# A change to a kernel

A Trainium2 kernel in raw Bass. Each change is traced through the code before it is run; then its result is given, and at the end why.

## The inputs

From the reference program:

~~~python
kernel_name = 'mk_conv_preact_d2_conv_nchw128_67c502'
_drawn_inputs = setup_inputs
def setup_inputs(seed: int = 0):
    np.random.seed(seed)
    _w = jnp.asarray
    def _rec_inputs():
        import jax
        import jax.numpy as jnp
        _gk = jax.random.key(seed)
        x = -0.000125 + 0.9999 * jax.random.normal(jax.random.fold_in(_gk, 1), (16, 128, 128, 128), jnp.float32)
        return x
    x = _rec_inputs()
    def _L0_conv_setup():
        import jax, jax.numpy as jnp
        import numpy as np
        key = jax.random.key(seed)
        k1, k2 = jax.random.split(key)
        x = jax.random.normal(k1, (16, 128, 128, 128), dtype=jnp.float32)
        weight = jax.random.normal(k2, (128, 128, 3, 3), dtype=jnp.float32)
        return {'x': x, 'weight': weight}
    _L0_conv_all = _L0_conv_setup()
    _L0_conv_in = {k: v for k, v in _L0_conv_all.items() if k in ('weight', )}
    del _L0_conv_all
    def _L1_conv_setup():
        import jax, jax.numpy as jnp
        import numpy as np
        key = jax.random.key(seed)
        k1, k2 = jax.random.split(key)
        z_e = jax.random.normal(k1, (32, 128, 64, 64), dtype=jnp.float32)
        embedding = jax.random.normal(k2, (512, 128), dtype=jnp.float32)
        return {'z_e': z_e, 'embedding': embedding}
    _L1_conv_all = _L1_conv_setup()
    _L1_conv_in = {k: v for k, v in _L1_conv_all.items() if k in ('embedding', )}
    del _L1_conv_all
    return {
        "x": x,
        "L0_conv_weight": _L0_conv_in["weight"],
        "L1_conv_embedding": _L1_conv_in["embedding"],
    }
def setup_inputs(seed=0):
    import zlib
    import numpy as np
    out = dict(_drawn_inputs(seed))
    spreads = {}
    factors = {}
    for name, (base, spread) in spreads.items():
        noise = np.random.default_rng([zlib.crc32(name.encode()), seed]).standard_normal(out[name].shape)
        drawn = base * np.exp(spread * noise) if base else spread * noise
        out[name] = jnp.asarray(drawn.astype(out[name].dtype))
    for name, factor in factors.items():
        out[name] = (out[name] * factor).astype(out[name].dtype)
    return out
~~~

## The kernel

This version passes the check below. Parts that the changes do not touch are left out, as marked.

~~~python
from contextlib import ExitStack
import numpy as np
import concourse.bass as bass
from concourse import mybir
F32 = mybir.dt.float32
F16 = mybir.dt.float16
I32 = mybir.dt.int32
U32 = mybir.dt.uint32
ALU = mybir.AluOpType
ACT = mybir.ActivationFunctionType
AX = mybir.AxisListType
P = 128
IMGS, H, W = 16, 128, 128
CODES = 512
BLOCKS = CODES // P
TAPS = 9
SEGS = 4
KW = 3
PROW = 2
COUPLES = 2 * PROW
ROWS = 4
CH = ROWS * W
TILES = CH // P
CPI = H // ROWS
PPI = CPI // 2
PAIRS = IMGS * PPI
HALO = 2
GROUP = 4
EPS = 1e-5
L_STAT = PPI + 1
L_LOAD = L_STAT + 1
L_VQZ = PPI + 1
L_VQ = L_VQZ + 1
L_OUT = L_VQ + 1
RING = L_LOAD + L_VQ + 2
ZS = 64.0
WS = 256.0
C_ID, C_GRP, C_CODE = 0, P, 2 * P
C_ALL = 2 * P + BLOCKS
def constants():
    c = np.zeros((P, C_ALL), np.float32)
    c[:, C_ID:C_ID + P] = np.eye(P)
    c[:, C_GRP:C_GRP + P] = np.kron(np.eye(P // GROUP), np.full((GROUP, GROUP), 1.0 / GROUP))
    c[:, C_CODE:C_CODE + BLOCKS] = np.arange(P)[:, None] + P * np.arange(BLOCKS)[None, :]
    return c
def walk(eng, pair, gn):
    def span(lo, hi, on):
        with eng.Fori(lo, hi) as t:
            pair(t, on)
    front = {"stats1"}
    conv = {"stats1", "convz", "conv", "end"}
    full = conv | {"vqz", "vq", "idx0", "idx1", "out0", "out1"}
    pair(-L_STAT, front)
    with eng.Fori(1, L_STAT - 1) as i:
        pair(i - L_STAT, front)
    gn(1, 0, -1)
    pair(-1, {"stats1", "convz"}, first=True)
    pair(0, conv - {"end"})
    pair(1, conv)
    span(2, 15, conv)
    gn(1, 1, 15)
    pair(15, conv, first=True)
    pair(16, conv)
    gn(2, 0, 17)
    pair(17, conv | {"vqz"})
    pair(18, conv | {"vqz", "vq", "idx1"})
    pair(19, full)
    span(20, 31, full)
    with eng.Fori(1, IMGS - 2) as j:
        gn(1, j + 1, PPI * j + 15)
        pair(PPI * j + 15, full, first=True)
        pair(PPI * j + 16, full)
        gn(2, j, PPI * j + 17)
        with eng.Fori(PPI * j + 17, PPI * j + 31) as t:
            pair(t, full)
    late = full - {"stats1"}
    j = IMGS - 2
    gn(1, j + 1, PPI * j + 15)
    pair(PPI * j + 15, late, first=True)
    pair(PPI * j + 16, late)
    gn(2, j, PPI * j + 17)
    span(PPI * j + 17, PPI * j + 31, late)
    pair(PAIRS - 1, late - {"convz"})
    tail = {"vqz", "vq", "idx0", "idx1", "out0", "out1"}
    pair(PAIRS, tail | {"end"})
    gn(2, IMGS - 1, PAIRS + 1)
    span(PAIRS + 1, PAIRS + L_VQZ, tail)
    pair(PAIRS + L_VQZ, tail - {"vqz"})
    pair(PAIRS + L_VQ, {"idx0", "out0", "out1"})
def program(nc, x, weight, embedding, const, out):
    ctx = ExitStack()
    with ctx:
        def sb(name, shape, dt=F32):
            return ctx.enter_context(nc.sbuf_tensor(name, shape, dt))
        def pb(name, shape, dt=F32):
            return ctx.enter_context(nc.psum_tensor(name, shape, dt))
        def sem(name):
            return ctx.enter_context(nc.semaphore(name))
# ... lines 99 to 106 left out
        t32 = [sb(f"t32{k}", [P, COUPLES, W + HALO]) for k in range(2)]
        th = sb("th", [P, 2, SEGS, COUPLES, W + HALO], F16)
        m1 = sb("m1", [P, COUPLES, W])
# ... lines 110 to 118 left out
        stat = [None, sb("stat1", [P, 2, PPI, 1]), sb("stat2", [P, 2, PPI, 1])]
        neg_shift = [None, sb("neg_shift1", [P, 1]), sb("neg_shift2", [P, 1])]
        next_shift = sb("next_shift", [P, 1])
        gn_ab = [None, sb("gn_ab1", [P, 2]), sb("gn_ab2", [P, 2])]
        gt = sb("gt", [P, 16])
        small = sb("small", [P, 16])
        conv_scale = small[:, 0:1]
        code_scale = small[:, 1:2]
# ... lines 127 to 146 left out
        ps_code = pb("ps_code", [P, CH])
        ps_gn = ps_idx
# ... lines 149 to 151 left out
        stat_done = [None, sem("stat1_done"), sem("stat2_done")]
        zb_done = sem("zb_done")
        t32_done = sem("t32_done")
        thi_done = sem("thi_done")
        th_done = sem("th_done")
        seg_done = sem("seg_done")
        m1_done = sem("m1_done")
        xm_done = sem("xm_done")
        x1_done = sem("x1_done")
        shift_done = sem("shift_done")
        z32v_done = sem("z32v_done")
# ... lines 163 to 169 left out
        row_done = sem("row_done")
        onehot_done = sem("onehot_done")
        code_done = sem("code_done")
        out_done = sem("out_done")
        gn_dve = sem("gn_dve")
        gn_pe = sem("gn_pe")
        gn_act = sem("gn_act")
        gn_ready = [None, sem("gn_ready1"), sem("gn_ready2")]
        in_const, in_w, in_e = sem("in_const"), sem("in_w"), sem("in_e")
        su_dve = sem("su_dve")
        su_pe = sem("su_pe")
        su_pool = sem("su_pool")
        GN_DVE = 16
        GN_MEANS, GN_DIST, GN_VAR = 5, 8, 9
        xv = x.rearrange("b c (k h r) w -> c b k h (r w)", h=2, r=ROWS)
        ov = out.rearrange("b c (k h r) w -> c b k h (r w)", h=2, r=ROWS)
        def pixels(pair):
            return ring[:, pair % RING, :, :, :].rearrange("p c e w -> p (c e w)")
        def slot(pair, h):
            return pixels(pair)[:, h * CH:(h + 1) * CH]
        def rows(pair, e):
            return ring[:, pair % RING, :, e, :]
        d = [zb[:, 2 * (i // 2):2 * (i // 2) + 2 * COUPLES, :].rearrange(
            "p (k e) w -> p k e w", e=2)[:, :, i % 2, :] for i in range(4)]
        seg_input = [(d[1], d[2], ALU.add), (d[2], d[1], ALU.subtract),
                     (d[0], d[2], ALU.subtract), (d[1], d[3], ALU.subtract)]
        def couples(ps):
            return ps[:, :].rearrange("p (k w) -> p k w", w=W)
        def gn_turn(k, m):
            if isinstance(m, int) and (k, m) in ((1, 0), (2, IMGS - 1)):
                return 0 if k == 1 else 2 * m + 1
            return 2 * m - 1 if k == 1 else 2 * m + 2
        def hold(eng, s, value):
            if not isinstance(value, int):
                value = eng.to_reg(value)
                eng.wait_ge(in_const, 16)
            eng.wait_ge(s, value)
        block = ctx.enter_context(nc.Block())
        @block.sync
        def _(sp):
            sp.dma_start(cst[:, :], const).then_inc(in_const, 16)
            sp.dma_start(w_nat.rearrange("p a b -> p (a b)"),
                         weight.rearrange("o c i j -> o (c i j)")).then_inc(in_w, 16)
            sp.dma_start(e_nat, embedding.rearrange("(b k) c -> k b c", k=P)).then_inc(in_e, 16)
            def load(p, h):
                if not (isinstance(p, int) and p == 0):
                    sp.wait_ge(loaded[h], 16 * p)
                sp.dma_start(slot(p, h), xv[:, p // PPI, p % PPI, h, :]).then_inc(loaded[h], 16)
            def store(p, h):
                values = 2 * p + h + 1, 16 * p
                if not isinstance(p, int):
                    values = [sp.to_reg(n) for n in values]
                sp.wait_ge(out_done, values[0])
                if not (isinstance(p, int) and p == 0):
                    sp.wait_ge(stored[h], values[1])
                sp.dma_start(ov[:, p // PPI, p % PPI, h, :], slot(p, h)).then_inc(stored[h], 16)
            for p in range(L_LOAD - L_STAT):
                for h in range(2):
                    load(p, h)
            def pair(t, on, first=False):
                for h in range(2):
                    if "stats1" in on and not (isinstance(t, int) and t + L_LOAD >= PAIRS):
                        if "reuse" in on:
                            sp.wait_ge(stored[h], 16 * (t + L_LOAD - RING + 1))
                        load(t + L_LOAD, h)
                    if f"out{h}" in on:
                        store(t - L_OUT, h)
            walk_loads(sp, pair, lambda: sp.wait_ge(su_dve, SU_DONE))
            for h in range(2):
                sp.wait_ge(stored[h], 16 * PAIRS)
        @block.scalar
        def _(act):
            def gn(k, m, t):
                turn = gn_turn(k, m)
                hold(act, gn_dve, GN_DVE * turn + GN_VAR)
                nc.scalar.activation(gt[:, 6:7], gt[:, 5:6], ACT.Sqrt).then_inc(gn_act, 1)
            def shift1(p):
                hold(act, loaded[0], 16 * (p + 1))
                nc.scalar.mul(neg_shift[1][:, :], pixels(p)[:, 0:1], -1.0).then_inc(shift_done, 1)
                hold(act, shift_done, p // PPI + 1)
            def stats(k, p, last):
                for k0, p0 in last:
                    hold(act, stat_done[k0], 2 * (p0 + 1))
                for n, func in enumerate((ACT.Identity, ACT.Square)):
                    nc.scalar.activation(junk[n][:, :], pixels(p), func, bias=neg_shift[k][:, :],
                                         accum_out=stat[k][:, n, p % PPI, :]
                                         ).then_inc(stat_done[k], 1)
            def row(t, h):
                if f"idx{h}" in row.on:
                    w = 2 * (t - L_VQ) + h - 1
                    hold(act, idx_spread, w + 1)
                    if not (isinstance(t, int) and w < 2):
                        hold(act, onehot_done, w - 1)
                    nc.scalar.copy(idx_row[1 - h][:, :], ps_idx[:, :]).then_inc(row_done, 1)
# ... lines 264 to 286 left out
            def hi(t, s):
                n = SEGS * (t + 1) + s
                hold(act, t32_done, n + 1)
                if not (isinstance(t, int) and t < 0):
                    hold(act, seg_done, n - SEGS + 1)
                nc.scalar.copy(th[:, 0, s, :, :], t32[s % 2][:, :, :]).then_inc(thi_done, 1)
            def z_vq(t, h):
                c = 2 * (t - L_VQZ) + h
                hold(act, gn_ready[2], (t - L_VQZ) // PPI + 1)
                if not (isinstance(t, int) and c < 2):
                    hold(act, zv_done, c - 1)
                nc.scalar.activation(z32v[h][:, :], slot(t - L_VQZ, h), ACT.Identity,
                                     bias=gn_ab[2][:, 1:2], scale=gn_ab[2][:, 0:1]
                                     ).then_inc(z32v_done, 1)
            def hi_vq(t, h):
                c = 2 * (t - L_VQZ) + h
                if not (isinstance(t, int) and c < 2):
                    hold(act, score_done, TILES * (c - 1))
                hold(act, z32v_done, c + 1)
                nc.scalar.copy(zv[h][:, 0, :], z32v[h][:, :]).then_inc(zhv_done, 1)
            def pair(t, on, first=False):
                row.on = on
                if "convz" in on:
                    z_halo(t, first)
                if "convz" in on:
                    z_rows(t, first)
                row(t, 0)
                if "conv" in on:
                    hold(act, seg_done, SEGS * t + 1)
                    if not (isinstance(t, int) and t < 1):
                        hold(act, xm_done, 2 * t)
                    nc.scalar.mul(m1[:, :, :], couples(ps_m[0]), conv_scale).then_inc(m1_done, 1)
                if "convz" in on:
                    hi(t, 0)
                if "end" in on:
                    hold(act, x1_done, 4 * t)
                    if "vqz" in on:
                        hold(act, gn_ready[2], (t - 1) // PPI)
                    stats(2, t - 1, [(1, t - 1 + L_STAT)] if "stats1" in on
                          else [(1, PAIRS - 1), (2, t - 2)])
                if "vqz" in on:
                    z_vq(t, 0)
                if "convz" in on:
                    hi(t, 1)
                if "vqz" in on:
                    hi_vq(t, 0)
                row(t, 1)
                if "convz" in on:
                    hi(t, 2)
                if "stats1" in on:
                    p = t + L_STAT
                    if first:
                        shift1(p)
                    for h in range(2):
                        hold(act, loaded[h], 16 * (p + 1))
                    stats(1, p, [(2, t - 1)] if "end" in on else
                          [] if isinstance(p, int) and p == 0 else [(1, p - 1)])
                if "vqz" in on:
                    z_vq(t, 1)
                    hi_vq(t, 1)
                if "convz" in on:
                    hi(t, 3)
            shift1(0)
            walk(act, pair, gn)
        @block.gpsimd
        def _(pool):
            pool.wait_ge(su_dve, SU_EMAX)
            nc.gpsimd.partition_all_reduce(small[:, 9:10], small[:, 8:9], P,
                                           bass.bass_isa.ReduceOp.max).then_inc(su_pool, 1)
            def transform(t, s):
                p = t + 1
                if s == 0:
                    hold(pool, zb_done, 3 * (p + 1))
                n = SEGS * p + s
                if not (isinstance(n, int) and n < 2):
                    hold(pool, th_done, n - 1)
                a, b, op = seg_input[s]
                nc.gpsimd.tensor_tensor(t32[s % 2][:, :, :], a, b, op).then_inc(t32_done, 1)
            def lo(t, s):
                hold(pool, thi_done, SEGS * (t + 1) + s + 1)
                nc.gpsimd.tensor_tensor(th[:, 1, s, :, :], t32[s % 2][:, :, :], th[:, 0, s, :, :],
                                        ALU.subtract).then_inc(th_done, 1)
            def lo_vq(t, h):
                hold(pool, zhv_done, 2 * (t - L_VQZ) + h + 1)
                nc.gpsimd.tensor_tensor(zv[h][:, 1, :], z32v[h][:, :], zv[h][:, 0, :],
                                        ALU.subtract).then_inc(zv_done, 1)
            def pair(t, on, first=False):
                if "convz" in on:
                    transform(t, 0)
                    transform(t, 1)
                    lo(t, 0)
                if "conv" in on:
                    hold(pool, m1_done, t + 1)
                    for e in range(2):
                        nc.gpsimd.tensor_tensor(rows(t, e), rows(t, e), m1[:, :, :],
                                                ALU.add).then_inc(xm_done, 1)
                if "convz" in on:
                    transform(t, 2)
                    lo(t, 1)
                if "vqz" in on:
                    lo_vq(t, 0)
                if "convz" in on:
                    transform(t, 3)
                    lo(t, 2)
                if "vqz" in on:
                    lo_vq(t, 1)
                if "convz" in on:
                    lo(t, 3)
            walk(pool, pair, lambda k, m, t: None)
        @block.tensor
        def _(pe):
            pe.wait_ge(su_dve, SU_SPLIT)
            n = 0
            for tap in range(SEGS * KW):
                for part, src in enumerate((w_hi, w_lo)):
                    if n >= 2:
                        pe.wait_ge(su_dve, SU_SPLIT + n - 1)
                    nc.tensor.transpose(ps_t16[n % 2], src[:, tap, :],
                                        id16[:, :]).then_inc(su_pe, 1)
# ... lines 406 to 415 left out
            mm.then_inc(su_pe, 1)
            pe.wait_ge(su_dve, SU_DONE)
            gn_read = []
            def gn(k, m, t):
                turn = gn_turn(k, m)
                grp = cst[:, C_GRP:C_GRP + P]
                pe.wait_ge(gn_dve, GN_DVE * turn + GN_MEANS)
                if not (isinstance(t, int) and t <= L_VQ):
                    pe.wait_ge(row_done, 2 * (t - L_VQ) - 1)
                nc.tensor.matmul(ps_gn[:, 0:2], grp, gt[:, 0:2], start=True, stop=True).then_inc(gn_pe, 1)
                pe.wait_ge(gn_dve, GN_DVE * turn + GN_DIST)
                nc.tensor.matmul(ps_gn[:, 2:3], grp, gt[:, 4:5], start=True, stop=True).then_inc(gn_pe, 1)
                gn_read[:] = [GN_DVE * turn + GN_VAR]
            products = [(j, wp, zp) for j in range(KW) for wp, zp in ((0, 0), (1, 0), (0, 1))]
            def segment(t, s, part):
                if part == 0:
                    pe.wait_ge(th_done, SEGS * t + s + 1)
                    if not (isinstance(t, int) and t < 1):
                        if s == 0:
                            pe.wait_ge(m1_done, t)
                        else:
                            pe.wait_ge(x1_done, 4 * (t - 1) + s + 1)
# ... lines 438 to 441 left out
                                          start=(n == 0), stop=(n == len(products) - 1))
                if part:
                    mm.then_inc(seg_done, 1)
            def pair(t, on, first=False):
                for h in range(2):
                    v = 2 * (t - L_VQ) + h
                    w = v - 1
                    for q in range(TILES):
                        if "vq" in on:
                            if q == 0:
                                pe.wait_ge(zv_done, v + 1)
                            if not (isinstance(t, int) and TILES * v + q < 2):
                                pe.wait_ge(best_done, TILES * v + q - 1)
                            tile = slice(q * P, (q + 1) * P)
                            ps = ps_score[q % 2][:, :]
                            nc.tensor.matmul(ps, zv[h][:, 0, tile], eT[:, 0, :], start=True, stop=False)
                            nc.tensor.matmul(ps, zv[h][:, 0, tile], eT[:, 1, :], start=False, stop=False)
                            nc.tensor.matmul(ps, zv[h][:, 1, tile], eT[:, 0, :],
                                             start=False, stop=True).then_inc(score_done, 1)
                        if "conv" in on:
                            segment(t, 2 * h + q // 2, q % 2)
                        if f"out{h}" in on and q == 0:
                            y = w - 1
                            pe.wait_ge(onehot_done, y + 1)
                            if not (isinstance(t, int) and y < 1):
                                pe.wait_ge(out_done, y)
                            for b in range(BLOCKS):
                                for part in range(2):
                                    mm = nc.tensor.matmul(
                                        ps_code[:, :], eR[:, part, b, :], onehot[:, b, :],
                                        start=(b == 0 and part == 0),
                                        stop=(b == BLOCKS - 1 and part == 1))
                            mm.then_inc(code_done, 1)
                        if f"idx{h}" in on and q == 1:
                            pe.wait_ge(idx_done, w + 1)
                            if gn_read:
                                pe.wait_ge(gn_dve, gn_read.pop())
                            if not (isinstance(t, int) and w < 1):
                                pe.wait_ge(row_done, w)
                            for r in range(TILES):
                                mm = nc.tensor.matmul(ps_idx[:, r * P:(r + 1) * P],
                                                      idx16[1 - h][:, r:r + 1].to_broadcast([P, P]),
                                                      id16[:, :], start=True, stop=True)
                            mm.then_inc(idx_spread, 1)
            walk(pe, pair, gn)
        @block.vector
        def _(dve):
            v = nc.vector
            steps = [0]
            def link(ins):
                steps[0] += 1
                ins.then_inc(su_dve, 1)
                dve.wait_ge(su_dve, steps[0])
            dve.wait_ge(in_w, 16)
# ... lines 496 to 552 left out
            v.tensor_scalar(code_bias[:, :], ps_score[0][:, :], small[:, 2:3], None,
                            ALU.mult).then_inc(su_dve, 1)
            dve.wait_ge(su_dve, SU_DONE)
            def gn(k, m, t):
                turn = gn_turn(k, m)
                at = [0]
                def link(ins):
                    at[0] += 1
                    ins.then_inc(gn_dve, 1)
                    hold(dve, gn_dve, GN_DVE * turn + at[0])
                hold(dve, stat_done[k], 2 * PPI * (m + 1))
                link(v.tensor_reduce(gt[:, 0:2], stat[k][:, :, :, 0], AX.X, ALU.add))
                link(v.tensor_scalar(gt[:, 0:2], gt[:, 0:2], 1.0 / (H * W), None, ALU.mult))
                link(v.tensor_tensor(gt[:, 2:3], gt[:, 0:1], gt[:, 0:1], ALU.mult))
                link(v.tensor_tensor(gt[:, 1:2], gt[:, 1:2], gt[:, 2:3], ALU.subtract))
                link(v.tensor_tensor(gt[:, 0:1], gt[:, 0:1], neg_shift[k][:, :], ALU.subtract))
                assert at[0] == GN_MEANS
                hold(dve, gn_pe, 2 * turn + 1)
                link(v.tensor_copy(gt[:, 8:10], ps_gn[:, 0:2]))
                link(v.tensor_tensor(gt[:, 3:4], gt[:, 0:1], gt[:, 8:9], ALU.subtract))
                link(v.tensor_tensor(gt[:, 4:5], gt[:, 3:4], gt[:, 3:4], ALU.mult))
                assert at[0] == GN_DIST
                hold(dve, gn_pe, 2 * turn + 2)
                link(v.scalar_tensor_tensor(gt[:, 5:6], ps_gn[:, 2:3], EPS, gt[:, 9:10],
                                            ALU.add, ALU.add))
                assert at[0] == GN_VAR
                hold(dve, gn_act, turn + 1)
                link(v.reciprocal(gt[:, 7:8], gt[:, 6:7]))
                link(v.tensor_tensor(gt[:, 10:11], gt[:, 7:8], gt[:, 7:8], ALU.mult))
                link(v.tensor_tensor(gt[:, 11:12], gt[:, 10:11], gt[:, 5:6], ALU.mult))
                link(v.tensor_scalar(gt[:, 12:13], gt[:, 11:12], -0.5, 1.5, ALU.mult, ALU.add))
                link(v.tensor_tensor(gt[:, 13:14], gt[:, 12:13], gt[:, 7:8], ALU.mult))
                if k == 2:
                    link(v.tensor_copy(neg_shift[2][:, :], next_shift[:, :]))
                else:
                    to = neg_shift[2] if isinstance(m, int) and m == 0 else next_shift
                    link(v.tensor_scalar(to[:, :], gt[:, 0:1], -1.0, None, ALU.mult))
                if not (isinstance(m, int) and m == 0):
                    if k == 1:
                        hold(dve, zb_done, 3 * PPI * m)
                    else:
                        hold(dve, z32v_done, CPI * m)
                link(v.tensor_scalar(gn_ab[k][:, 0:1], gt[:, 13:14], ZS, None, ALU.mult))
                assert at[0] == GN_DVE
                v.scalar_tensor_tensor(gn_ab[k][:, 1:2], gt[:, 8:9], -1.0, gn_ab[k][:, 0:1],
                                       ALU.mult, ALU.mult).then_inc(gn_ready[k], 1)
            def pair(t, on, first=False):
                for h in range(2):
                    c = 2 * (t - L_VQ) + h
                    w = c - 1
                    def top(q):
                        if "vq" not in on:
                            return
                        hold(dve, score_done, TILES * c + q + 1)
                        if not (isinstance(t, int) and TILES * c + q < 2):
                            hold(dve, place_done, TILES * c + q - 1)
                        v.tensor_tensor_reduce(scores[q % 2][:, :], ps_score[q % 2][:, :],
                                               code_bias[:, :], 1.0, -3.0e38, ALU.add, ALU.max,
                                               best[q % 2][:, 0:1]).then_inc(best_done, 1)
                    def find(c, q, h):
                        hold(dve, best_done, TILES * c + q + 1)
                        v.max_index(place[h][:, q, :], best[q % 2][:, :],
                                    scores[q % 2][:, :]).then_inc(place_done, 1)
                    def add(p, s, e, scale, step):
                        if step > 2:
                            hold(dve, x1_done, 4 * p + step - 2)
                        v.scalar_tensor_tensor(rows(p, e), couples(ps_m[s]), scale, rows(p, e),
                                               ALU.mult, ALU.add).then_inc(x1_done, 1)
                    top(0)
                    if f"idx{h}" in on:
                        find(w, TILES - 1, 1 - h)
                    if "end" in on and h == 0:
                        hold(dve, seg_done, SEGS * t)
                        add(t - 1, 3, 1, neg_conv_scale, 4)
                    if "conv" in on and h == 1:
                        hold(dve, seg_done, SEGS * t + 2)
                        hold(dve, xm_done, 2 * (t + 1))
                        add(t, 1, 0, conv_scale, 1)
# ... lines 631 to 636 left out
                    top(1)
                    if "vq" in on:
                        find(c, 0, h)
                    if f"out{h}" in on:
                        hold(dve, code_done, w)
                        y = slot(t - L_OUT, h)
                        v.scalar_tensor_tensor(y, ps_code[:, :], code_scale, y,
                                               ALU.mult, ALU.add).then_inc(out_done, 1)
                    top(2)
                    if "vq" in on:
                        find(c, 1, h)
                    if f"idx{h}" in on:
# ... lines 649 to 651 left out
                        for b in range(BLOCKS):
                            last = v.tensor_scalar(onehot[:, b, :], idx_row[1 - h][:, :],
                                                   cst[:, C_CODE + b:C_CODE + b + 1], None,
                                                   ALU.is_equal)
                        last.then_inc(onehot_done, 1)
                    top(3)
                    if "vq" in on:
                        find(c, 2, h)
                    if "conv" in on and h == 1:
                        hold(dve, seg_done, SEGS * t + 3)
                        add(t, 2, 0, conv_scale, 3)
            walk(dve, pair, gn)
SU_EMAX = 3
SU_SPLIT = 34
SU_DONE = SU_SPLIT + 2 * (SEGS * KW + BLOCKS) + 1
# ... lines 667 to 678 left out
def kernel(x, L0_conv_weight, L1_conv_embedding):
# ... lines 680 to 683 left out
    for name, a in (("x", x), ("weight", L0_conv_weight), ("embedding", L1_conv_embedding),
# ... lines 685 to 687 left out
        args.append(nc.dram_tensor(f"in_{name}", a.shape, mybir.dt.from_np(a.dtype),
                                   kind="ExternalInput").ap())
    args.append(nc.dram_tensor("out_0", x.shape, F32, kind="ExternalOutput").ap())
# ... lines 691 to 694 left out
~~~

## The check

Each version is built for the chip and then run in the instruction-level simulator with its race detector on. The run must end, and the outputs must be finite and agree with the reference within bounds. A version can fail by a data race, a semaphore race, a deadlock, NaN or inf, wrong values, a read of memory that it has not written, or a refusal by the build. The simulator fills memory that was never written with NaN and refuses most reads of bytes that still belong to an earlier tile.

## Change 1, to the kernel above

~~~diff
--- before.py
+++ after.py
@@ -43,50 +43,50 @@
     c[:, C_GRP:C_GRP + P] = np.kron(np.eye(P // GROUP), np.full((GROUP, GROUP), 1.0 / GROUP))
     c[:, C_CODE:C_CODE + BLOCKS] = np.arange(P)[:, None] + P * np.arange(BLOCKS)[None, :]
     return c
-def walk(eng, pair, gn):
+def walk(eng, pair):
     def span(lo, hi, on):
         with eng.Fori(lo, hi) as t:
             pair(t, on)
-    front = {"stats1"}
-    conv = {"stats1", "convz", "conv", "end"}
-    full = conv | {"vqz", "vq", "idx0", "idx1", "out0", "out1"}
+    front = {"stats1", "no_vq"}
+    convz = front | {"convz"}
+    conv = convz | {"conv", "end"}
+    full = conv - {"no_vq"} | {"vqz", "vq", "idx0", "idx1", "out0", "out1"}
     pair(-L_STAT, front)
-    with eng.Fori(1, L_STAT - 1) as i:
+    with eng.Fori(1, L_STAT - 2) as i:
         pair(i - L_STAT, front)
-    gn(1, 0, -1)
-    pair(-1, {"stats1", "convz"}, first=True)
+    pair(-2, front, gn=(1, 0))
+    pair(-1, convz, first=True)
     pair(0, conv - {"end"})
     pair(1, conv)
-    span(2, 15, conv)
-    gn(1, 1, 15)
-    pair(15, conv, first=True)
-    pair(16, conv)
-    gn(2, 0, 17)
-    pair(17, conv | {"vqz"})
-    pair(18, conv | {"vqz", "vq", "idx1"})
-    pair(19, full)
-    span(20, 31, full)
+    span(2, PPI - 2, conv)
+    pair(PPI - 2, conv, gn=(1, 1))
+    pair(PPI - 1, conv, first=True)
+    pair(PPI, conv)
+    pair(PPI + 1, conv | {"vqz"}, gn=(2, 0))
+    pair(PPI + 2, conv - {"no_vq"} | {"vqz", "vq", "idx1"})
+    pair(PPI + 3, full)
+    span(PPI + 4, 2 * PPI - 2, full)
     with eng.Fori(1, IMGS - 2) as j:
-        gn(1, j + 1, PPI * j + 15)
-        pair(PPI * j + 15, full, first=True)
-        pair(PPI * j + 16, full)
-        gn(2, j, PPI * j + 17)
-        with eng.Fori(PPI * j + 17, PPI * j + 31) as t:
+        pair(PPI * j + PPI - 2, full, gn=(1, j + 1))
+        pair(PPI * j + PPI - 1, full, first=True)
+        pair(PPI * j + PPI, full)
+        pair(PPI * j + PPI + 1, full, gn=(2, j))
+        with eng.Fori(PPI * j + PPI + 2, PPI * j + 2 * PPI - 2) as t:
             pair(t, full)
     late = full - {"stats1"}
-    j = IMGS - 2
-    gn(1, j + 1, PPI * j + 15)
-    pair(PPI * j + 15, late, first=True)
-    pair(PPI * j + 16, late)
-    gn(2, j, PPI * j + 17)
-    span(PPI * j + 17, PPI * j + 31, late)
+    last = PAIRS - PPI
+    pair(last - 2, full, gn=(1, IMGS - 1))
+    pair(last - 1, late, first=True)
+    pair(last, late)
+    pair(last + 1, late, gn=(2, IMGS - 2))
+    span(last + 2, PAIRS - 1, late)
     pair(PAIRS - 1, late - {"convz"})
-    tail = {"vqz", "vq", "idx0", "idx1", "out0", "out1"}
+    tail = {"no_conv", "vqz", "vq", "idx0", "idx1", "out0", "out1"}
     pair(PAIRS, tail | {"end"})
-    gn(2, IMGS - 1, PAIRS + 1)
-    span(PAIRS + 1, PAIRS + L_VQZ, tail)
+    pair(PAIRS + 1, tail, gn=(2, IMGS - 1))
+    span(PAIRS + 2, PAIRS + L_VQZ, tail)
     pair(PAIRS + L_VQZ, tail - {"vqz"})
-    pair(PAIRS + L_VQ, {"idx0", "out0", "out1"})
+    pair(PAIRS + L_VQ, {"no_conv", "idx0", "out0", "out1"})
 def program(nc, x, weight, embedding, const, out):
     ctx = ExitStack()
     with ctx:
@@ -170,6 +170,7 @@
         row_done = sem("row_done")
         onehot_done = sem("onehot_done")
         code_done = sem("code_done")
+        code_scaled = sem("code_scaled")
         out_done = sem("out_done")
         gn_dve = sem("gn_dve")
         gn_pe = sem("gn_pe")
@@ -179,8 +180,9 @@
         su_dve = sem("su_dve")
         su_pe = sem("su_pe")
         su_pool = sem("su_pool")
-        GN_DVE = 16
-        GN_MEANS, GN_DIST, GN_VAR = 5, 8, 9
+        GN_DVE = 13
+        GN_MEANS, GN_DIST, GN_VAR = 4, 7, 8
+        NO_CONV = 2 * (PAIRS - L_VQ) - 2
         xv = x.rearrange("b c (k h r) w -> c b k h (r w)", h=2, r=ROWS)
         ov = out.rearrange("b c (k h r) w -> c b k h (r w)", h=2, r=ROWS)
         def pixels(pair):
@@ -199,11 +201,20 @@
             if isinstance(m, int) and (k, m) in ((1, 0), (2, IMGS - 1)):
                 return 0 if k == 1 else 2 * m + 1
             return 2 * m - 1 if k == 1 else 2 * m + 2
+        def gn_half(gn):
+            return None if gn is None else 2 - gn[0]
         def hold(eng, s, value):
             if not isinstance(value, int):
                 value = eng.to_reg(value)
                 eng.wait_ge(in_const, 16)
             eng.wait_ge(s, value)
+        def lo(eng, t, s):
+            hold(eng, thi_done, SEGS * (t + 1) + s + 1)
+            eng.tensor_tensor(th[:, 1, s, :, :], t32[s % 2][:, :, :], th[:, 0, s, :, :],
+                              ALU.subtract).then_inc(th_done, 1)
+        def add_m1(eng, t, e):
+            hold(eng, m1_done, t + 1)
+            eng.tensor_tensor(rows(t, e), rows(t, e), m1[:, :, :], ALU.add).then_inc(xm_done, 1)
         block = ctx.enter_context(nc.Block())
         @block.sync
         def _(sp):
@@ -226,7 +237,7 @@
             for p in range(L_LOAD - L_STAT):
                 for h in range(2):
                     load(p, h)
-            def pair(t, on, first=False):
+            def pair(t, on, first=False, gn=None):
                 for h in range(2):
                     if "stats1" in on and not (isinstance(t, int) and t + L_LOAD >= PAIRS):
                         if "reuse" in on:
@@ -239,10 +250,9 @@
                 sp.wait_ge(stored[h], 16 * PAIRS)
         @block.scalar
         def _(act):
-            def gn(k, m, t):
-                turn = gn_turn(k, m)
-                hold(act, gn_dve, GN_DVE * turn + GN_VAR)
-                nc.scalar.activation(gt[:, 6:7], gt[:, 5:6], ACT.Sqrt).then_inc(gn_act, 1)
+            def gn_root(gn):
+                hold(act, gn_dve, GN_DVE * gn_turn(*gn) + GN_VAR)
+                nc.scalar.activation(gt[:, 11:12], gt[:, 10:11], ACT.Sqrt).then_inc(gn_act, 1)
             def shift1(p):
                 hold(act, loaded[0], 16 * (p + 1))
                 nc.scalar.mul(neg_shift[1][:, :], pixels(p)[:, 0:1], -1.0).then_inc(shift_done, 1)
@@ -304,12 +314,20 @@
                     hold(act, score_done, TILES * (c - 1))
                 hold(act, z32v_done, c + 1)
                 nc.scalar.copy(zv[h][:, 0, :], z32v[h][:, :]).then_inc(zhv_done, 1)
-            def pair(t, on, first=False):
+            def scale_codes(t, h):
+                y = 2 * (t - L_VQ) + h - 2
+                hold(act, code_done, y + 1)
+                hold(act, xm_done, 2 * PAIRS)
+                hold(act, out_done, y)
+                nc.scalar.mul(m1[:, :, :], couples(ps_code), code_scale).then_inc(code_scaled, 1)
+            def pair(t, on, first=False, gn=None):
                 row.on = on
                 if "convz" in on:
                     z_halo(t, first)
                 if "convz" in on:
                     z_rows(t, first)
+                if "no_conv" in on and "out0" in on:
+                    scale_codes(t, 0)
                 row(t, 0)
                 if "conv" in on:
                     hold(act, seg_done, SEGS * t + 1)
@@ -318,36 +336,46 @@
                     nc.scalar.mul(m1[:, :, :], couples(ps_m[0]), conv_scale).then_inc(m1_done, 1)
                 if "convz" in on:
                     hi(t, 0)
-                if "end" in on:
-                    hold(act, x1_done, 4 * t)
-                    if "vqz" in on:
-                        hold(act, gn_ready[2], (t - 1) // PPI)
-                    stats(2, t - 1, [(1, t - 1 + L_STAT)] if "stats1" in on
-                          else [(1, PAIRS - 1), (2, t - 2)])
-                if "vqz" in on:
-                    z_vq(t, 0)
-                if "convz" in on:
-                    hi(t, 1)
-                if "vqz" in on:
-                    hi_vq(t, 0)
-                row(t, 1)
-                if "convz" in on:
-                    hi(t, 2)
                 if "stats1" in on:
                     p = t + L_STAT
                     if first:
                         shift1(p)
                     for h in range(2):
                         hold(act, loaded[h], 16 * (p + 1))
-                    stats(1, p, [(2, t - 1)] if "end" in on else
-                          [] if isinstance(p, int) and p == 0 else [(1, p - 1)])
+                    if "end" in on and not (isinstance(t, int) and t < 2):
+                        before = [(2, t - 2)]
+                    else:
+                        before = [] if isinstance(p, int) and p == 0 else [(1, p - 1)]
+                    stats(1, p, before)
+                if "convz" in on:
+                    hi(t, 1)
+                if "vqz" in on and gn is None:
+                    z_vq(t, 0)
+                    hi_vq(t, 0)
+                if "no_conv" in on and "out1" in on:
+                    scale_codes(t, 1)
+                row(t, 1)
+                if "convz" in on:
+                    hi(t, 2)
+                if gn is not None and gn[0] == 2:
+                    gn_root(gn)
+                if "vqz" in on and gn is not None:
+                    z_vq(t, 0)
+                    hi_vq(t, 0)
+                if "end" in on:
+                    hold(act, x1_done, 4 * t)
+                    if "vqz" in on:
+                        hold(act, gn_ready[2], (t - 1) // PPI)
+                    stats(2, t - 1, [(1, t + L_STAT)] if "stats1" in on else [(2, t - 2)])
                 if "vqz" in on:
                     z_vq(t, 1)
                     hi_vq(t, 1)
                 if "convz" in on:
                     hi(t, 3)
+                if gn is not None and gn[0] == 1:
+                    gn_root(gn)
             shift1(0)
-            walk(act, pair, gn)
+            walk(act, pair)
         @block.gpsimd
         def _(pool):
             pool.wait_ge(su_dve, SU_EMAX)
@@ -362,37 +390,51 @@
                     hold(pool, th_done, n - 1)
                 a, b, op = seg_input[s]
                 nc.gpsimd.tensor_tensor(t32[s % 2][:, :, :], a, b, op).then_inc(t32_done, 1)
-            def lo(t, s):
-                hold(pool, thi_done, SEGS * (t + 1) + s + 1)
-                nc.gpsimd.tensor_tensor(th[:, 1, s, :, :], t32[s % 2][:, :, :], th[:, 0, s, :, :],
-                                        ALU.subtract).then_inc(th_done, 1)
             def lo_vq(t, h):
                 hold(pool, zhv_done, 2 * (t - L_VQZ) + h + 1)
                 nc.gpsimd.tensor_tensor(zv[h][:, 1, :], z32v[h][:, :], zv[h][:, 0, :],
                                         ALU.subtract).then_inc(zv_done, 1)
-            def pair(t, on, first=False):
+            def add_codes(t, h):
+                y = 2 * (t - L_VQ) + h - 2
+                hold(pool, code_scaled, y - NO_CONV + 1)
+                nc.gpsimd.tensor_tensor(slot(t - L_OUT, h), slot(t - L_OUT, h), m1[:, :, :].rearrange(
+                    "p k w -> p (k w)"), ALU.add).then_inc(out_done, 1)
+            def pair(t, on, first=False, gn=None):
+                if "no_vq" in on:
+                    if "convz" in on:
+                        for s in range(SEGS):
+                            transform(t, s)
+                    if "vqz" in on:
+                        for h in range(2):
+                            lo_vq(t, h)
+                    return
+                if "no_conv" in on:
+                    for h in range(2):
+                        if f"out{h}" in on:
+                            add_codes(t, h)
+                        if "vqz" in on:
+                            lo_vq(t, h)
+                    return
                 if "convz" in on:
                     transform(t, 0)
                     transform(t, 1)
-                    lo(t, 0)
+                    lo(pool, t, 0)
                 if "conv" in on:
-                    hold(pool, m1_done, t + 1)
                     for e in range(2):
-                        nc.gpsimd.tensor_tensor(rows(t, e), rows(t, e), m1[:, :, :],
-                                                ALU.add).then_inc(xm_done, 1)
+                        add_m1(pool, t, e)
                 if "convz" in on:
                     transform(t, 2)
-                    lo(t, 1)
+                    lo(pool, t, 1)
                 if "vqz" in on:
                     lo_vq(t, 0)
                 if "convz" in on:
                     transform(t, 3)
-                    lo(t, 2)
+                    lo(pool, t, 2)
                 if "vqz" in on:
                     lo_vq(t, 1)
                 if "convz" in on:
-                    lo(t, 3)
-            walk(pool, pair, lambda k, m, t: None)
+                    lo(pool, t, 3)
+            walk(pool, pair)
         @block.tensor
         def _(pe):
             pe.wait_ge(su_dve, SU_SPLIT)
@@ -416,16 +458,20 @@
             mm.then_inc(su_pe, 1)
             pe.wait_ge(su_dve, SU_DONE)
             gn_read = []
-            def gn(k, m, t):
-                turn = gn_turn(k, m)
+            def gn_sums(gn, step, spread):
+                turn = gn_turn(*gn)
                 grp = cst[:, C_GRP:C_GRP + P]
-                pe.wait_ge(gn_dve, GN_DVE * turn + GN_MEANS)
-                if not (isinstance(t, int) and t <= L_VQ):
-                    pe.wait_ge(row_done, 2 * (t - L_VQ) - 1)
-                nc.tensor.matmul(ps_gn[:, 0:2], grp, gt[:, 0:2], start=True, stop=True).then_inc(gn_pe, 1)
-                pe.wait_ge(gn_dve, GN_DVE * turn + GN_DIST)
-                nc.tensor.matmul(ps_gn[:, 2:3], grp, gt[:, 4:5], start=True, stop=True).then_inc(gn_pe, 1)
-                gn_read[:] = [GN_DVE * turn + GN_VAR]
+                if step == 0:
+                    pe.wait_ge(gn_dve, GN_DVE * turn + GN_MEANS)
+                    if spread is not None:
+                        pe.wait_ge(row_done, spread)
+                    nc.tensor.matmul(ps_gn[:, 0:2], grp, gt[:, 2:4],
+                                     start=True, stop=True).then_inc(gn_pe, 1)
+                else:
+                    pe.wait_ge(gn_dve, GN_DVE * turn + GN_DIST)
+                    nc.tensor.matmul(ps_gn[:, 2:3], grp, gt[:, 7:8],
+                                     start=True, stop=True).then_inc(gn_pe, 1)
+                    gn_read[:] = [GN_DVE * turn + GN_VAR]
             products = [(j, wp, zp) for j in range(KW) for wp, zp in ((0, 0), (1, 0), (0, 1))]
             def segment(t, s, part):
                 if part == 0:
@@ -442,7 +488,7 @@
                                           start=(n == 0), stop=(n == len(products) - 1))
                 if part:
                     mm.then_inc(seg_done, 1)
-            def pair(t, on, first=False):
+            def pair(t, on, first=False, gn=None):
                 for h in range(2):
                     v = 2 * (t - L_VQ) + h
                     w = v - 1
@@ -483,7 +529,9 @@
                                                       idx16[1 - h][:, r:r + 1].to_broadcast([P, P]),
                                                       id16[:, :], start=True, stop=True)
                             mm.then_inc(idx_spread, 1)
-            walk(pe, pair, gn)
+                        if h == gn_half(gn) and q >= 2:
+                            gn_sums(gn, q - 2, w + 1 if f"idx{h}" in on else None)
+            walk(pe, pair)
         @block.vector
         def _(dve):
             v = nc.vector
@@ -553,50 +601,59 @@
             v.tensor_scalar(code_bias[:, :], ps_score[0][:, :], small[:, 2:3], None,
                             ALU.mult).then_inc(su_dve, 1)
             dve.wait_ge(su_dve, SU_DONE)
-            def gn(k, m, t):
+            def gn_part(gn, part):
+                k, m = gn
                 turn = gn_turn(k, m)
-                at = [0]
-                def link(ins):
-                    at[0] += 1
-                    ins.then_inc(gn_dve, 1)
-                    hold(dve, gn_dve, GN_DVE * turn + at[0])
-                hold(dve, stat_done[k], 2 * PPI * (m + 1))
-                link(v.tensor_reduce(gt[:, 0:2], stat[k][:, :, :, 0], AX.X, ALU.add))
-                link(v.tensor_scalar(gt[:, 0:2], gt[:, 0:2], 1.0 / (H * W), None, ALU.mult))
-                link(v.tensor_tensor(gt[:, 2:3], gt[:, 0:1], gt[:, 0:1], ALU.mult))
-                link(v.tensor_tensor(gt[:, 1:2], gt[:, 1:2], gt[:, 2:3], ALU.subtract))
-                link(v.tensor_tensor(gt[:, 0:1], gt[:, 0:1], neg_shift[k][:, :], ALU.subtract))
-                assert at[0] == GN_MEANS
-                hold(dve, gn_pe, 2 * turn + 1)
-                link(v.tensor_copy(gt[:, 8:10], ps_gn[:, 0:2]))
-                link(v.tensor_tensor(gt[:, 3:4], gt[:, 0:1], gt[:, 8:9], ALU.subtract))
-                link(v.tensor_tensor(gt[:, 4:5], gt[:, 3:4], gt[:, 3:4], ALU.mult))
-                assert at[0] == GN_DIST
-                hold(dve, gn_pe, 2 * turn + 2)
-                link(v.scalar_tensor_tensor(gt[:, 5:6], ps_gn[:, 2:3], EPS, gt[:, 9:10],
-                                            ALU.add, ALU.add))
-                assert at[0] == GN_VAR
-                hold(dve, gn_act, turn + 1)
-                link(v.reciprocal(gt[:, 7:8], gt[:, 6:7]))
-                link(v.tensor_tensor(gt[:, 10:11], gt[:, 7:8], gt[:, 7:8], ALU.mult))
-                link(v.tensor_tensor(gt[:, 11:12], gt[:, 10:11], gt[:, 5:6], ALU.mult))
-                link(v.tensor_scalar(gt[:, 12:13], gt[:, 11:12], -0.5, 1.5, ALU.mult, ALU.add))
-                link(v.tensor_tensor(gt[:, 13:14], gt[:, 12:13], gt[:, 7:8], ALU.mult))
-                if k == 2:
-                    link(v.tensor_copy(neg_shift[2][:, :], next_shift[:, :]))
+                def col(n):
+                    return gt[:, n:n + 1]
+                def after(step):
+                    hold(dve, gn_dve, GN_DVE * turn + step)
+                if part == "means":
+                    hold(dve, stat_done[k], 2 * PPI * (m + 1))
+                    v.tensor_reduce(gt[:, 0:2], stat[k][:, :, :, 0], AX.X, ALU.add).then_inc(gn_dve, 1)
+                    after(1)
+                    v.tensor_scalar(gt[:, 4:6], gt[:, 0:2], 1.0 / (H * W), None,
+                                    ALU.mult).then_inc(gn_dve, 1)
+                    after(2)
+                    v.tensor_tensor(col(2), col(4), neg_shift[k][:, :], ALU.subtract).then_inc(gn_dve, 1)
+                    v.scalar_tensor_tensor(col(3), col(4), col(4), col(5), ALU.mult,
+                                           ALU.subtract).then_inc(gn_dve, 1)
+                elif part == "distance":
+                    hold(dve, gn_pe, 2 * turn + 1)
+                    v.tensor_copy(gt[:, 8:10], ps_gn[:, 0:2]).then_inc(gn_dve, 1)
+                    v.tensor_tensor(col(6), col(2), ps_gn[:, 0:1], ALU.subtract).then_inc(gn_dve, 1)
+                    after(6)
+                    v.tensor_tensor(col(7), col(6), col(6), ALU.mult).then_inc(gn_dve, 1)
+                elif part == "variance":
+                    hold(dve, gn_pe, 2 * turn + 2)
+                    after(7)
+                    v.scalar_tensor_tensor(col(10), ps_gn[:, 2:3], EPS, col(9),
+                                           ALU.add, ALU.subtract).then_inc(gn_dve, 1)
                 else:
-                    to = neg_shift[2] if isinstance(m, int) and m == 0 else next_shift
-                    link(v.tensor_scalar(to[:, :], gt[:, 0:1], -1.0, None, ALU.mult))
-                if not (isinstance(m, int) and m == 0):
-                    if k == 1:
-                        hold(dve, zb_done, 3 * PPI * m)
+                    hold(dve, gn_act, turn + 1)
+                    v.reciprocal(col(12), col(11)).then_inc(gn_dve, 1)
+                    after(9)
+                    v.scalar_tensor_tensor(col(13), col(12), col(10), col(12), ALU.mult,
+                                           ALU.mult).then_inc(gn_dve, 1)
+                    after(10)
+                    v.tensor_scalar(col(14), col(13), -0.5, 1.5, ALU.mult, ALU.add).then_inc(gn_dve, 1)
+                    if k == 2:
+                        v.tensor_copy(neg_shift[2][:, :], next_shift[:, :]).then_inc(gn_dve, 1)
                     else:
-                        hold(dve, z32v_done, CPI * m)
-                link(v.tensor_scalar(gn_ab[k][:, 0:1], gt[:, 13:14], ZS, None, ALU.mult))
-                assert at[0] == GN_DVE
-                v.scalar_tensor_tensor(gn_ab[k][:, 1:2], gt[:, 8:9], -1.0, gn_ab[k][:, 0:1],
-                                       ALU.mult, ALU.mult).then_inc(gn_ready[k], 1)
-            def pair(t, on, first=False):
+                        to = neg_shift[2] if isinstance(m, int) and m == 0 else next_shift
+                        v.tensor_scalar(to[:, :], col(2), -1.0, None, ALU.mult).then_inc(gn_dve, 1)
+                    if not (isinstance(m, int) and m == 0):
+                        if k == 1:
+                            hold(dve, zb_done, 3 * PPI * m)
+                        else:
+                            hold(dve, z32v_done, CPI * m)
+                    after(12)
+                    v.scalar_tensor_tensor(gn_ab[k][:, 0:1], col(14), ZS, col(12), ALU.mult,
+                                           ALU.mult).then_inc(gn_dve, 1)
+                    after(GN_DVE)
+                    v.scalar_tensor_tensor(gn_ab[k][:, 1:2], col(8), -1.0, gn_ab[k][:, 0:1],
+                                           ALU.mult, ALU.mult).then_inc(gn_ready[k], 1)
+            def pair(t, on, first=False, gn=None):
                 for h in range(2):
                     c = 2 * (t - L_VQ) + h
                     w = c - 1
@@ -624,6 +681,18 @@
                     if "end" in on and h == 0:
                         hold(dve, seg_done, SEGS * t)
                         add(t - 1, 3, 1, neg_conv_scale, 4)
+                    if h == gn_half(gn):
+                        gn_part(gn, "means")
+                    if "no_vq" in on and h == 0:
+                        if "convz" in on:
+                            lo(dve, t, 0)
+                        if "conv" in on:
+                            for e in range(2):
+                                add_m1(dve, t, e)
+                        if "convz" in on:
+                            lo(dve, t, 1)
+                    if gn is not None and gn[0] == 2 and h == 1:
+                        gn_part(gn, "variance")
                     if "conv" in on and h == 1:
                         hold(dve, seg_done, SEGS * t + 2)
                         hold(dve, xm_done, 2 * (t + 1))
@@ -637,7 +706,9 @@
                     top(1)
                     if "vq" in on:
                         find(c, 0, h)
-                    if f"out{h}" in on:
+                    if gn is not None and gn[0] == 2 and h == 1:
+                        gn_part(gn, "scalars")
+                    if f"out{h}" in on and "no_conv" not in on:
                         hold(dve, code_done, w)
                         y = slot(t - L_OUT, h)
                         v.scalar_tensor_tensor(y, ps_code[:, :], code_scale, y,
@@ -654,13 +725,21 @@
                                                    cst[:, C_CODE + b:C_CODE + b + 1], None,
                                                    ALU.is_equal)
                         last.then_inc(onehot_done, 1)
+                    if h == gn_half(gn):
+                        gn_part(gn, "distance")
                     top(3)
                     if "vq" in on:
                         find(c, 2, h)
                     if "conv" in on and h == 1:
                         hold(dve, seg_done, SEGS * t + 3)
                         add(t, 2, 0, conv_scale, 3)
-            walk(dve, pair, gn)
+                    if "no_vq" in on and "convz" in on and h == 1:
+                        lo(dve, t, 2)
+                        lo(dve, t, 3)
+                if gn is not None and gn[0] == 1:
+                    gn_part(gn, "variance")
+                    gn_part(gn, "scalars")
+            walk(dve, pair)
 SU_EMAX = 3
 SU_SPLIT = 34
 SU_DONE = SU_SPLIT + 2 * (SEGS * KW + BLOCKS) + 1
~~~

### Trace

1. Hunks in order.
   - `walk`: `gn` steps become a `gn=(k, m)` argument of a pair. Early pairs carry `no_vq`, tail pairs `no_conv`.
   - New semaphore `code_scaled`. GN_DVE 16→13, marks 4/7/8, NO_CONV.
   - `lo` and `add_m1` become shared helpers (th, t32, rows, m1; th_done, xm_done).
   - SP: signature only.
   - ACT: `gn_root` on gt 10/11, stats order swapped, `scale_codes` (ps_code→m1).
   - Pool: `add_codes`, `no_vq` and `no_conv` branches.
   - PE: `gn_sums` inside q=2,3 of one half.
   - DVE: `gn_part` in four parts, `lo`/`add_m1` under `no_vq`, output add skipped under `no_conv`.

2. Does the walk still cover every pair once? PPI=16, L_STAT=17, L_VQZ=17, L_VQ=18, L_OUT=19, PAIRS=256. Front runs -17, -16..-3, -2, then -1, 0, 1, 2..13, 14, 15, 16, 17, 18, 19, 20..29. Loop j=1 gives 30, 31, 32, 33, 34..45; j=13 ends at 237. Then 238..241, 242..254, 255, 256, 257, 258..272, 273, 274. Pair 238 keeps `stats1`, with p=255. Coverage is complete.

3. Do the turn counts match? Means make 4 increments, distance 3 (7), variance 1 (8), scalars 5 (13). `gn_turn` gives 0, 1, 2, 3, ... 29, 30, 31 in walk order, and PE makes two gn_pe increments per turn. All thresholds agree.

4. Is the arithmetic the same? col3 = mean² − E[x²], so col9 is minus the mean variance, and col10 = distance + EPS − col9 is right. col13 = r·v·r, col14 = 1.5 − 0.5·col13, scale = col14·ZS·col12. Shift uses −col2. Same values as before.

5. DVE read-after-write: the Trainium skill's VectorE page says a same-engine read needs a semaphore. col4/5 follow `after(2)`, col6 `after(6)`, col9 `after(7)`, col12 `after(9)`, col13 `after(10)`, col14 `after(12)`, gn_ab `after(13)`. col2 in distance is behind gn_pe, whose matmul waited for 4. col10 is behind gn_act, which waited for 8. Every read has its wait.

6. Bank of ps_gn (= ps_idx). PE's first matmul waits `row_done` w+1, so ACT has read this half's spread. The second waits 7, covering both DVE reads. The next spread pops GN_VAR. For k=2 the pop is in h=1 of the same pair; for k=1 in the next pair's h=0. Turns at -2 and 14 have no spread after them, but the next turn's PE wait on GN_MEANS lies behind the variance in DVE order. No two engines meet in the bank.

7. Deadlock, k=2 in a full pair (t=33)? ACT reaches `gn_root` after row(t,1) and hi(t,2). row(t,1) needs PE's spread in h=1, which needs GN_VAR; DVE issues variance in h=1 before scalars, and it needs PE's step 1 from h=0 q=3. That needs distance, which follows the h=0 onehot. hi(t,2) needs Pool transform(t,2), ahead of lo_vq(t,0), and seg_done 4t+3 from PE h=1 q=1. Where idx_done is raised is left out; the onehot chain requires it before the spread. Scalars then wait for gn_act, and PE's q=3 score needs only top(1), already issued. z32v_done 32m ends with pair t−1. No cycle appears.

8. Deadlock, k=1 (t=30)? Means in h=1 wait for stats(1, 47), which ACT now runs after hi(t,0). PE step 0 at q=2, distance, then top(3) needs the q=3 score, issued before step 1. `gn_root` ends ACT's pair; hi(t,3) needs seg_done 4t+4, issued before step 1 as well. zb_done 3·16·2=96 is the count through p=31, matching z for t=30. Ends without a loop.

9. Deadlock under `no_vq`, t=17 with gn (2,0)? DVE h=0 runs means, lo(0), add_m1, lo(1), distance. lo(1) needs hi(t,1), which needs seg_done 4t+2 from PE h=0 q=3, before step 1 there; step 0 at q=2 needs only means. Pool transform(2) waits lo(0), transform(3) waits lo(1). hi(t,2) needs transform(2). lo(2), lo(3) come at the end, after scalars, and hi(t,3) needs transform(3) only. It proceeds. At t=-1 hi skips seg_done, and transforms wait zb_done 3.

10. Can th_done or xm_done be raised out of order when DVE hands over to Pool at 18? transform(18,1) has n=77 and waits th_done 76, which includes DVE's lo(17,3); Pool's first lo follows it. For xm_done, ACT's m1 write at 18 waits 36, and Pool's add waits m1_done 19. Both handovers are ordered.

11. Stats reorder. stats(1,p) waits (2,t−2), stats(2,t−1) waits (1,t+17). At t=1 the `t < 2` branch uses (1,17). At 239 the late form waits (2,237). junk stays ordered. stat1 is overwritten for the next image only after `gn_root` (count 8 includes the reduce). stat2 and neg_shift[2] likewise: at t=33 stats(2,32) waits gn_ready[2] 2.

12. Tail output. At t=256, y=474=NO_CONV. `scale_codes` waits code_done 475, xm_done 512 and out_done 474, the last DVE output. Pool waits code_scaled 1 and raises out_done to 475. For y=475 ACT waits 475, so m1 is free; out_done's two producers are ordered by ACT's wait for 474 and Pool's for code_scaled 1. PE's `out_done` y wait still guards ps_code. Last y at t=274 is 511, giving 512 stores' counts.

13. What went away with DVE's `hold(dve, code_done, w)`? It ordered the onehot rewrite after the code matmul. Lines before that rewrite are left out. ACT's `scale_codes(t, h)` waits code_done y+1 = w and stands before row(t,h). The rewrite consumes the row ACT then makes, counted by row_done, so a row_done wait carries the order.

14. Cycle in the tail at 257? Pool: add_codes 0, lo_vq 0, add_codes 1. lo_vq 0 needs hi_vq(t,0), after scale_codes 1 and row 1 on ACT. scale_codes 1 needs add_codes 0 and PE's h=1 q=0 code matmul, which needs the h=0 onehot. All come earlier, so it runs.

15. Legality. add_codes is SBUF only, so GpSimd avoids PSUM; m1 flattens to 512 like slot. Each DVE operation has at most one PSUM tensor input. `walk_loads` is left out; its third argument takes no parameters, so it is not the old `gn`.

16. Forecast: no fault found. The riskiest access is the onehot rewrite without the output branch's `hold(dve, code_done, w)` in the tail, closed by `hold(act, code_done, y + 1)` ahead of `row(t, 0)` and `row(t, 1)`. Remaining risk is the left-out lines and a missed wait cycle. The version is expected to pass.

Verdict before the run: it passes the check (chance of passing: 84 in 100).

### Result

The version passed the check.

## Why change 1 passed

A near version deadlocked:

~~~text
DeadlockException: Deadlock detected!
simulate(): machine quiescent with 33 timeline(s) still parked — deadlock:
  core 0 I-147: parked on SemWait { wait: SyncWait { sync_type: semaphore, id: 127, ant_name: Some("out_done"), wait_mode: sem_ge_imm, wait_value: Some(1), wait_reg: None }, receive_overhead_ns: 0 }
  core 0 I-2671: parked on SemWait { wait: SyncWait { sync_type: semaphore, id: 109, ant_name: Some("th_done"), wait_mode: sem_ge_imm, wait_value: Some(74), wait_reg: None }, receive_overhead_ns: 35 }
[cut]
~~~

From that version to this one:

~~~diff
--- before.py
+++ after.py
@@ -682,4 +682,6 @@
                         hold(dve, seg_done, SEGS * t)
                         add(t - 1, 3, 1, neg_conv_scale, 4)
+                    if h == gn_half(gn):
+                        gn_part(gn, "means")
                     if "no_vq" in on and h == 0:
                         if "convz" in on:
@@ -690,6 +692,4 @@
                         if "convz" in on:
                             lo(dve, t, 1)
-                    if h == gn_half(gn):
-                        gn_part(gn, "means")
                     if gn is not None and gn[0] == 2 and h == 1:
                         gn_part(gn, "variance")
~~~

The easiest place to break is pair 17, `pair(PPI + 1, conv | {"vqz"}, gn=(2, 0))`, the only pair with `no_vq` whose norm half is 0. There DVE runs both the means and `lo(dve, t, 1)` in h=0.

That `lo` waits `thi_done` 74, so ACT's `hi(17, 1)`, which waits `seg_done` 73 − 4 + 1 = 70. PE raises 70 with `segment(17, 1, 1)` at q=3. In front of it, at q=2, stands `gn_sums` step 0, which waits for `GN_MEANS`. With `gn_part(gn, "means")` issued ahead of the `lo` calls, that wait is met by DVE work needing only statistics finished in pair 16.

The near version put the means after `lo(dve, t, 1)`. That closes a ring: DVE `lo`, ACT `hi`, PE segment, PE `gn_sums`, DVE means. Its message shows a wait on `th_done` 74, likely Pool's `transform(17, 3)` (n = 75, waits n − 1), starved of that same `lo`. The wait on `out_done` 1 fits the first store, which cannot come yet.

The rule comes from the code: instructions issued in program order on each engine, with waits crossing between them. At pair 14 the means are in h=1, so the `lo` calls of h=0 come first in either version.

The trace in hindsight. Step 9 decided it: means first, `seg_done` 4t+2 at q=3, step 0 at q=2 needing only the means. Step 16 nevertheless named the onehot rewrite as riskiest.

False in step 9: "hi(t,3) needs transform(3) only". At t=17 it also waits `seg_done` 75 − 4 + 1 = 72.

False in step 6: "For k=2 the pop is in h=1 of the same pair". Pair 17 has no `idx1`, so that turn's pop is in h=1 of pair 18.

Steps 7 and 13 rested partly on left-out lines, for `idx_done` and the wait before the onehot rewrite. The pass settles both doubts for the simulator; nothing here was run on a chip.

To carry over. When a step that had its own slot is folded into another loop's body, follow each engine's new program order in every special pair, asking whether work placed ahead of a producer waits on an engine that is itself waiting for that producer.
